# A change to a kernel

A Trainium2 kernel in raw Bass for eight cores. Each change is traced through the code before it is run; then its result is given, and at the end why.

## The inputs

From the reference program:

~~~python
kernel_name = 'mk_dlrm_tower_d1_rec_r8_1a91f6'
~~~

The reference program's inputs, by name, type and shape, before any split over the cores:

~~~text
dense_ctx: float32 [2048, 16]
ids: int32 [2048, 32]
tbl_0: float32 [1000, 256]
tbl_1: float32 [12500, 256]
tbl_2: float32 [1250, 256]
tbl_3: float32 [12500, 256]
tbl_4: float32 [1000, 256]
tbl_5: float32 [1000, 256]
tbl_6: float32 [1000, 256]
tbl_7: float32 [1000, 256]
tbl_8: float32 [12500, 256]
tbl_9: float32 [1250, 256]
tbl_10: float32 [1000, 256]
tbl_11: float32 [1250, 256]
tbl_12: float32 [1000, 256]
tbl_13: float32 [1250, 256]
tbl_14: float32 [1250, 256]
tbl_15: float32 [12500, 256]
tbl_16: float32 [1250, 256]
tbl_17: float32 [12500, 256]
tbl_18: float32 [1250, 256]
tbl_19: float32 [1250, 256]
tbl_20: float32 [12500, 256]
tbl_21: float32 [1000, 256]
tbl_22: float32 [12500, 256]
tbl_23: float32 [12500, 256]
tbl_24: float32 [1250, 256]
tbl_25: float32 [1000, 256]
tbl_26: float32 [1250, 256]
tbl_27: float32 [1250, 256]
tbl_28: float32 [1250, 256]
tbl_29: float32 [1000, 256]
tbl_30: float32 [1000, 256]
tbl_31: float32 [1000, 256]
W_top1: float32 [512, 512]
b_top1: float32 [512]
W_top2: float32 [512, 256]
b_top2: float32 [256]
W_top3: float32 [256, 1]
~~~

## The kernel

This version passes the check below.

~~~python
from contextlib import ExitStack
import concourse.bass as bass
from concourse import mybir
from concourse.alu_op_type import AluOpType as ALU
NCORES = 8
P = 128
NFIELD = 32
NDIM = 256
NCHUNK = NDIM // P
NDENSE = 16
NSLOT = P // NFIELD
NPAIR = NFIELD * (NFIELD - 1) // 2
NCLASS = 2
NROW = NFIELD // NCLASS
SKEW = NFIELD + NCLASS
RUN = SKEW // 2
NPICK = P
SIZES = (16, 16, 16, 8, 8)
PARTS = ((0, 1), (2,), (3,), (4,))
PAIR = 2 * NFIELD
UNIT = 2
SINGLES = 2
ROUND = 4
RING = 16
AHEAD = 4
LOAD_BEHIND = (0, 2, 4, 6)
NHID = (4, 512, 256)
BATCH_BEFORE_DOTS = {"pick": 2}
BATCH_AFTER_DOTS = {"turn": 0, "features": 4}
LATE_BATCH_BEFORE_DOTS = {"pick": 2, "features": 7}
LATE_BATCH_AFTER_DOTS = {"turn": 0}
PART_BEFORE_DOTS = {"score": 12}
PART_AFTER_DOTS = {"layer1a": 4, "layer1b": 6, "flip": 8, "layer2": 10, "layer3": 14}
TILED_BEFORE_DOTS = {"score": 10}
TILED_AFTER_DOTS = {"layer1a": 4, "layer1b": 4, "flip": 6, "layer2": 8, "layer3": 12}
def pair_rows():
    rows = []
    for start in range(0, (NPAIR + NDENSE) // NCLASS, NPICK):
        for a in range(NCLASS):
            for feature in range(start, start + NPICK):
                n, k = divmod(feature, RUN)
                row, field = divmod(SKEW * n + k + 1, NFIELD)
                i, j = sorted((NCLASS * row + a, field))
                rows.append(NPAIR + n if i == j else i * (NFIELD - 1) - i * (i - 1) // 2 + j - i - 1)
    return rows
def batches():
    return [(sum(SIZES[:b]), n) for b, n in enumerate(SIZES)]
def part_ranges():
    starts = [first for first, n in batches()]
    return [(starts[p[0]], sum(SIZES[b] for b in p)) for p in PARTS]
def plan(ngroup):
    sizes = [UNIT] * ((ngroup - SINGLES) // UNIT) + [1] * SINGLES
    units = [(sum(sizes[:u]), n) for u, n in enumerate(sizes)]
    rounds = [(first, ROUND) for first in range(0, ngroup - ROUND, ROUND)] + [(ngroup - ROUND, ROUND - 1), (ngroup - 1, 1)]
    ends = [first + n for first, n in batches()]
    part_ends = [first + n for first, n in part_ranges()]
    last, last_part = len(ends) - 1, len(part_ends) - 1
    def stages_at(unit, of_batch, of_late_batch, of_part, of_tiled_part):
        first, n = unit
        at = [(stage, b) for b in range(last)
              for stage, after in (of_batch if b < last - 1 else of_late_batch).items()
              if first < ends[b] + after <= first + n]
        at += [(stage, p) for p in range(last_part - 1)
               for stage, after in (of_part if len(PARTS[p]) > 1 else of_tiled_part).items()
               if first < part_ends[p] + after <= first + n]
        return at
    stages = []
    for u, unit in enumerate(units):
        stages.append(("rows", u))
        stages += stages_at(unit, BATCH_BEFORE_DOTS, LATE_BATCH_BEFORE_DOTS, PART_BEFORE_DOTS,
                            TILED_BEFORE_DOTS)
        stages += [("dots", w) for w in (u - 1, u) if w >= 0 and (sum(units[w]) in ends) == (w == u)]
        stages += stages_at(unit, BATCH_AFTER_DOTS, LATE_BATCH_AFTER_DOTS, PART_AFTER_DOTS,
                            TILED_AFTER_DOTS)
    stages.append(("finish", last_part))
    return units, rounds, stages
def dlrm_tower(nc, early, table, consts, out):
    fp32 = mybir.dt.float32
    int32 = mybir.dt.int32
    uint32 = mybir.dt.uint32
    ACT = mybir.ActivationFunctionType
    ngroup = early.shape[1] - P - 1
    units, rounds, stages = plan(ngroup)
    batch = batches()
    nbatch, nunit = len(batch), len(units)
    last = nbatch - 1
    K1, nhid1, nhid2 = NHID
    M1 = nhid1 // P
    NHALF = K1 // NCLASS
    assert NHALF == 2 and NROW == NDENSE
    part = part_ranges()
    npart = len(part)
    last_part = npart - 1
    part_of = {b: p for p, of in enumerate(PARTS) for b in of}
    samples = [n * NSLOT for first, n in part]
    tiles = [P // n for n in samples]
    outs1 = [nhid1 // t for t in tiles]
    outs2 = [nhid2 // t for t in tiles]
    assert all(n * t == P for n, t in zip(samples, tiles))
    NXP = 2
    HALF_ROWS = NROW // NHALF
    unit_of_end = {first + n: u for u, (first, n) in enumerate(units)}
    round_ending = {unit_of_end[first + n]: r for r, (first, n) in enumerate(rounds)}
    round_of = {g: r for r, (first, n) in enumerate(rounds) for g in range(first, first + n)}
    batch_of = {g: b for b, (first, n) in enumerate(batch) for g in range(first, first + n)}
    ctx = ExitStack()
    with ctx:
        def sb(name, shape, dt=fp32):
            return ctx.enter_context(nc.sbuf_tensor(name, shape, dt))
        def pb(name, shape):
            return ctx.enter_context(nc.psum_tensor(name, shape, fp32))
        def sem(name):
            return ctx.enter_context(nc.semaphore(name))
        early_sb = sb("early_sb", [P, ngroup + 1 + P], int32)
        places_sb = early_sb[:, 0:ngroup + 1]
        ident = early_sb[:, ngroup + 1:].bitcast(fp32)
        row_of = sb("row_of", [P, ngroup], int32)
        rows = sb("rows", [P, ngroup, NDIM])
        rows_t = sb("rows_t", [P, RING, NCHUNK, P])
        dots = [sb(f"dots{b}", [P, NROW, NFIELD]) for b in range(nbatch)]
        square = [sb(f"square{b}", [P, 1 + NROW * SKEW]) for b in range(nbatch)]
        feat = sb("feat", [P, nbatch, NROW * RUN])
        consts_sb = sb("consts_sb", list(consts.shape))
        ncap = 1 + nbatch * NROW
        small_sizes = sorted({n for n in samples if n < P})
        widths = [ncap, M1, nhid2, nhid2, K1 * nhid1, M1 * nhid2]
        for n in small_sizes:
            widths += [nhid1 * n // P, nhid2 * n // P, nhid2 * n // P, n]
        starts = [sum(widths[:i]) for i in range(len(widths) + 1)]
        fields = [consts_sb[:, left:right] for left, right in zip(starts, starts[1:])]
        cap_dense, bias1_t, bias2, weight3, w1_flat, w2_flat = fields[0:6]
        small_parts = {n: fields[6 + 4 * i:10 + 4 * i] for i, n in enumerate(small_sizes)}
        w1_sb = w1_flat.rearrange("p (k n) -> p k n", n=nhid1)
        w2_sb = w2_flat.rearrange("p (k n) -> p k n", n=nhid2)
        feat_t = sb("feat_t", [P, K1, ngroup * NSLOT])
        sum1 = [sb(f"sum1_{p}", [P, outs1[p]]) for p in range(npart)]
        hid1 = [sb(f"hid1_{p}", [P, outs1[p]]) for p in range(npart)]
        weighed = [sb(f"weighed{p}", [P, outs2[p]]) for p in range(npart)]
        part_score = sb("part_score", [P, npart])
        y_row = sb("y_row", [1, ngroup * NSLOT])
        xp = [pb(f"xp{i}", [P, UNIT, NCHUNK, P]) for i in range(NXP)]
        gp = [pb(f"gp{i}", [P, ROUND * P]) for i in range(2)]
        mlp = [pb(f"mlp{i}", [P, nhid1]) for i in range(4)]
        early_loaded = sem("early_loaded")
        consts_loaded = sem("consts_loaded")
        row_of_ready = sem("row_of_ready")
        gathered = [sem(f"gathered{u}") for u in range(nunit)]
        transposed = sem("transposed")
        rows_t_act = sem("rows_t_act")
        rows_t_dve = sem("rows_t_dve")
        multiplied = sem("multiplied")
        dots_act = sem("dots_act")
        dots_dve = sem("dots_dve")
        turned = sem("turned")
        feat_ready = sem("feat_ready")
        first_ready = sem("first_ready")
        feat_transposed = sem("feat_transposed")
        feat_t_ready = sem("feat_t_ready")
        layer1_done = sem("layer1_done")
        sum1_ready = sem("sum1_ready")
        flipped = sem("flipped")
        hid1_ready = sem("hid1_ready")
        layer2_done = sem("layer2_done")
        part_score_ready = sem("part_score_ready")
        layer3_done = sem("layer3_done")
        y_ready = sem("y_ready")
        y_stored = sem("y_stored")
        def features_psum(b, h):
            return (xp[0][:, 0, 0, :], mlp[3][:, 0:P])[h] if b == last else mlp[1 + 2 * h][:, 0:P]
        def layer1_psum(p):
            return gp[0][:, 0:outs1[p]] if p == last_part else mlp[0][:, 0:outs1[p]]
        def flip_psum(p):
            return xp[0][:, 0, 0, 0:outs1[p]] if p == last_part else mlp[1][:, 0:outs1[p]]
        def layer2_psum(p):
            return xp[1][:, 0, 0, 0:outs2[p]] if p == last_part else mlp[2][:, 0:outs2[p]]
        def layer3_psum(p):
            return gp[1][0:1, 0:samples[p]] if p == last_part else mlp[3][0:1, 0:samples[p]]
        def sample_range(first, n):
            return slice(first * NSLOT, (first + n) * NSLOT)
        def rows_t_taken(engine, u):
            if u % 2 == 0:
                engine.wait_ge(rows_t_act, u // 2 + 1)
            else:
                engine.wait_ge(rows_t_dve, u // 2 + 1)
        def rows_t_at(u):
            first, n = units[u]
            return rows_t[:, first % RING:first % RING + n, :, :]
        def round_dots(r, slot):
            q = slice(NFIELD * slot, NFIELD * (slot + 1))
            first, n = rounds[r]
            b = batch_of[first]
            start = first - batch[b][0]
            block = gp[r % 2][q, 0:n * P].rearrange("p (g f) -> p g f", f=P)[:, :, q]
            return dots[b][q, start:start + n, :], block
        def rounds_upto(b):
            return sum(batch_of[first] <= b for first, n in rounds)
        def y_place(p):
            return y_row[0:1, sample_range(*part[p])]
        block = ctx.enter_context(nc.Block())
        @block.sync
        def _(sp):
            sp.dma_start(early_sb[:, :], early).then_inc(early_loaded, 16)
            for i, u in enumerate(LOAD_BEHIND):
                part = slice(i * P // len(LOAD_BEHIND), (i + 1) * P // len(LOAD_BEHIND))
                sp.wait_ge(gathered[u], 16 * units[u][1])
                sp.dma_start(consts_sb[part, :], consts[part, :]).then_inc(consts_loaded, 16)
            sp.wait_ge(y_ready, npart)
            sp.dma_start(out.rearrange("b w -> w b"), y_row[:, :]).then_inc(y_stored, 16)
            sp.wait_ge(y_stored, 16)
        @block.gpsimd
        def _(pool):
            pool.wait_ge(row_of_ready, 1)
            for u, (first, n) in enumerate(units):
                if u >= AHEAD:
                    pool.wait_ge(transposed, u - AHEAD + 1)
                for g in range(first, first + n):
                    pool.indirect_dma_start(
                        out=rows[:, g, :], out_offset=None, in_=table[:, :],
                        in_offset=bass.IndirectOffsetOnAxis(ap=row_of[:, g:g + 1].bitcast(uint32), axis=0),
                    ).then_inc(gathered[u], 16)
        @block.tensor
        def _(pe):
            def transpose_rows(u):
                first, n = units[u]
                pe.wait_ge(gathered[u], 16 * n)
                if u >= NXP:
                    rows_t_taken(pe, u - NXP)
                for h in range(n):
                    for c in range(NCHUNK):
                        done = nc.tensor.transpose(xp[u % NXP][:, h, c, :], rows[:, first + h, c * P:(c + 1) * P],
                                                   ident[:, :])
                done.then_inc(transposed, 1)
            def multiply_rows(u):
                first, n = units[u]
                rows_t_taken(pe, u)
                r = round_of[first]
                start = rounds[r][0]
                if first == start and r >= 2:
                    pe.wait_ge(dots_act, r - 1)
                    pe.wait_ge(dots_dve, r - 1)
                for g in range(first, first + n):
                    step = PAIR if batch_of[g] == last else P
                    for c in range(NCHUNK):
                        for q in range(0, P, step):
                            x = rows_t[:, g % RING, c, q:q + step]
                            at = (g - start) * P + q
                            done = nc.tensor.matmul(gp[r % 2][q:q + step, at:at + step], x, x,
                                                    start=(c == 0), stop=(c == NCHUNK - 1))
                if u in round_ending:
                    done.then_inc(multiplied, 1)
            def transpose_features(b, h):
                pe.wait_ge(feat_ready, b * NHALF + h + 1)
                pe.wait_ge(first_ready, b * NHALF + h + 1)
                if h == 0 and b > 0:
                    pe.wait_ge(feat_t_ready, b * NHALF)
                if h == 0 and b < last and part_of[b] > 0:
                    pe.wait_ge(y_ready, part_of[b])
                nc.tensor.transpose(features_psum(b, h), feat[:, b, h * NPICK:(h + 1) * NPICK],
                                    ident[:, :]).then_inc(feat_transposed, 1)
            def layer1_chunk(p, k):
                if k % NCLASS == 0:
                    pe.wait_ge(feat_t_ready, PARTS[p][-1] * NHALF + k // NCLASS + 1)
                n = samples[p]
                for j in range(tiles[p]):
                    done = nc.tensor.matmul(layer1_psum(p)[j * n:(j + 1) * n, :], feat_t[:, k, sample_range(*part[p])],
                                            w1_sb[:, k, j * outs1[p]:(j + 1) * outs1[p]],
                                            start=(k == 0), stop=(k == K1 - 1))
                if k == K1 - 1:
                    done.then_inc(layer1_done, 1)
            def flip(p):
                pe.wait_ge(sum1_ready, p + 1)
                for c in range(outs1[p] // P):
                    at = slice(c * P, (c + 1) * P)
                    done = nc.tensor.transpose(flip_psum(p)[:, at], sum1[p][:, at], ident[:, :])
                done.then_inc(flipped, 1)
            def layer2_bias(p):
                n = samples[p]
                for j in range(tiles[p]):
                    q = j * n
                    nc.tensor.matmul(layer2_psum(p)[q:q + n, :], ident[:, q:q + 1].broadcast_to([P, n]),
                                     bias2 if n == P else small_parts[n][1], start=True, stop=False)
            def layer2_chunks(p, chunks):
                n = samples[p]
                if 0 in chunks:
                    pe.wait_ge(hid1_ready, p + 1)
                for k in chunks:
                    had, c = divmod(k, M1 // tiles[p])
                    for j in range(tiles[p]):
                        done = nc.tensor.matmul(layer2_psum(p)[j * n:(j + 1) * n, :],
                                                hid1[p][:, c * P + had * n:c * P + (had + 1) * n],
                                                w2_sb[:, k, j * outs2[p]:(j + 1) * outs2[p]],
                                                start=False, stop=(k == M1 - 1))
                if M1 - 1 in chunks:
                    done.then_inc(layer2_done, 1)
            def layer3(p):
                pe.wait_ge(part_score_ready, p + 1)
                n = samples[p]
                nc.tensor.matmul(layer3_psum(p), part_score[:, p:p + 1], ident[:, :] if n == P else small_parts[n][3],
                                 start=True, stop=True).then_inc(layer3_done, 1)
            def finish(p):
                before = p - 1
                for k in range(K1):
                    layer1_chunk(before, k)
                for h in range(NHALF):
                    transpose_features(last, h)
                flip(before)
                for k in range(K1):
                    layer1_chunk(p, k)
                layer2_bias(before)
                layer2_chunks(before, range(0, M1 // 2))
                flip(p)
                layer2_bias(p)
                layer2_chunks(before, range(M1 // 2, M1))
                layer2_chunks(p, range(M1))
                layer3(before)
                layer3(p)
            pe.wait_ge(early_loaded, 16)
            for stage, at in stages:
                if stage == "rows":
                    transpose_rows(at)
                elif stage == "dots":
                    multiply_rows(at)
                elif stage == "features":
                    if at == 0:
                        pe.wait_ge(consts_loaded, 16 * len(LOAD_BEHIND))
                    for h in range(NHALF):
                        transpose_features(at, h)
                elif stage == "layer1a":
                    for k in range(0, K1 // 2):
                        layer1_chunk(at, k)
                elif stage == "layer1b":
                    for k in range(K1 // 2, K1):
                        layer1_chunk(at, k)
                elif stage == "flip":
                    flip(at)
                elif stage == "layer2":
                    layer2_bias(at)
                    layer2_chunks(at, range(M1))
                elif stage == "layer3":
                    layer3(at)
                elif stage == "finish":
                    finish(at)
        @block.scalar
        def _(act):
            def take_rows_t(u):
                if u % 2 == 0:
                    n = units[u][1]
                    act.wait_ge(transposed, u + 1)
                    nc.scalar.copy(rows_t_at(u), xp[u % NXP][:, 0:n, :, :]).then_inc(rows_t_act, 1)
            def take_dots(u):
                if u in round_ending:
                    r = round_ending[u]
                    act.wait_ge(multiplied, r + 1)
                    for slot in (0, 1):
                        done = nc.scalar.copy(*round_dots(r, slot))
                    done.then_inc(dots_act, 1)
            def pick(b):
                skewed = square[b][:, 2:2 + (NROW - 1) * SKEW].rearrange("p (r s) -> p r s", s=SKEW)
                run = feat[:, b, :].rearrange("p (r k) -> p r k", k=RUN)
                for h in range(NHALF):
                    act.wait_ge(turned, b * NHALF + h + 1)
                    r = slice(h * HALF_ROWS, min((h + 1) * HALF_ROWS, NROW - 1))
                    nc.scalar.copy(run[:, r, 1:], skewed[:, r, 0:RUN - 1]).then_inc(feat_ready, 1)
            def take_flip(p):
                act.wait_ge(flipped, p + 1)
                if samples[p] == P:
                    for c in range(M1):
                        at = slice(c * P, (c + 1) * P)
                        done = nc.scalar.activation(hid1[p][:, at], flip_psum(p)[:, at], ACT.Relu,
                                                    bias=bias1_t[:, c:c + 1])
                else:
                    done = nc.scalar.activation(hid1[p][:, :], flip_psum(p), ACT.Relu)
                done.then_inc(hid1_ready, 1)
            def take_layer3(p):
                act.wait_ge(layer3_done, p + 1)
                nc.scalar.copy(y_place(p), layer3_psum(p)).then_inc(y_ready, 1)
            def finish(p):
                pick(last)
                take_flip(p - 1)
                take_flip(p)
                take_layer3(p - 1)
                take_layer3(p)
            for stage, at in stages:
                if stage == "rows":
                    take_rows_t(at)
                elif stage == "dots":
                    take_dots(at)
                elif stage == "pick":
                    pick(at)
                elif stage == "flip":
                    take_flip(at)
                elif stage == "layer3":
                    take_layer3(at)
                elif stage == "finish":
                    finish(at)
        @block.vector
        def _(dve):
            def take_rows_t(u):
                if u % 2 == 1:
                    n = units[u][1]
                    dve.wait_ge(transposed, u + 1)
                    nc.vector.tensor_copy(rows_t_at(u), xp[u % NXP][:, 0:n, :, :]).then_inc(rows_t_dve, 1)
            def take_dots(u):
                if u in round_ending:
                    r = round_ending[u]
                    dve.wait_ge(multiplied, r + 1)
                    for slot in (2, 3):
                        done = nc.vector.tensor_copy(*round_dots(r, slot))
                    done.then_inc(dots_dve, 1)
            def turn(b):
                dve.wait_ge(dots_act, rounds_upto(b))
                dve.wait_ge(dots_dve, rounds_upto(b))
                if b == 0:
                    dve.wait_ge(consts_loaded, 16 * len(LOAD_BEHIND))
                for h in range(NHALF):
                    i = slice(h * NFIELD // NHALF, (h + 1) * NFIELD // NHALF)
                    nc.vector.transpose(
                        square[b][:, i.start * NROW:i.stop * NROW].rearrange("p (i g) -> p i g", g=NROW),
                        dots[b][:, :, i].rearrange("p g i -> p i g")).then_inc(turned, 1)
                skewed = square[b][:, 1:].rearrange("p (r s) -> p r s", s=SKEW)
                run = feat[:, b, :].rearrange("p (r k) -> p r k", k=RUN)
                for h in range(NHALF):
                    dve.wait_ge(turned, b * NHALF + h + 1)
                    r = slice(h * HALF_ROWS, (h + 1) * HALF_ROWS)
                    at = 1 + b * NROW
                    nc.vector.scalar_tensor_tensor(run[:, r, 0], skewed[:, r, 0], cap_dense[:, 0:1],
                                                   cap_dense[:, at + r.start:at + r.stop],
                                                   ALU.min, ALU.add).then_inc(first_ready, 1)
            def take_features(b, h):
                n = batch[b][1]
                dve.wait_ge(feat_transposed, b * NHALF + h + 1)
                mine = feat_t[:, h * NCLASS:(h + 1) * NCLASS, sample_range(*batch[b])]
                every = features_psum(b, h).rearrange("p (s a g) -> p a s g", a=NCLASS, g=NROW)
                nc.vector.tensor_copy(mine.rearrange("p a (s g) -> p a s g", g=n),
                                      every[:, :, :, 0:n]).then_inc(feat_t_ready, 1)
            def take_layer1(p):
                dve.wait_ge(layer1_done, p + 1)
                if samples[p] == P:
                    done = nc.vector.tensor_copy(sum1[p][:, :], layer1_psum(p))
                else:
                    done = nc.vector.tensor_tensor(sum1[p][:, :], layer1_psum(p), small_parts[samples[p]][0], ALU.add)
                done.then_inc(sum1_ready, 1)
            def take_score(p):
                dve.wait_ge(layer2_done, p + 1)
                nc.vector.scalar_tensor_tensor(weighed[p][:, :], layer2_psum(p), 0.0,
                                               weight3 if samples[p] == P else small_parts[samples[p]][2],
                                               ALU.max, ALU.mult,
                                               accum_out=part_score[:, p:p + 1]).then_inc(part_score_ready, 1)
            def finish(p):
                turn(last)
                take_layer1(p - 1)
                for h in range(NHALF):
                    take_features(last, h)
                take_layer1(p)
                take_score(p - 1)
                take_score(p)
            dve.wait_ge(early_loaded, 16)
            nc.vector.tensor_tensor(row_of[:, :], places_sb[:, 0:ngroup],
                                    places_sb[:, ngroup:].broadcast_to([P, ngroup]), ALU.add).then_inc(row_of_ready, 1)
            for b, (first, n) in enumerate(batch):
                if n < NROW:
                    nc.vector.memset(dots[b][:, n:, :], 0.0)
            for stage, at in stages:
                if stage == "rows":
                    take_rows_t(at)
                elif stage == "dots":
                    take_dots(at)
                elif stage == "turn":
                    turn(at)
                elif stage == "features":
                    for h in range(NHALF):
                        take_features(at, h)
                elif stage == "layer1b":
                    take_layer1(at)
                elif stage == "score":
                    take_score(at)
                elif stage == "finish":
                    finish(at)
def kernel(**inputs):
    import numpy as np
    import concourse.bacc as bacc
    from concourse.bass_utils import run_bass_kernel_spmd
    x = {name: np.asarray(a) for name, a in inputs.items()}
    tables = [x[f"tbl_{n}"] for n in range(NFIELD)]
    samples = x["ids"].shape[0] // NCORES
    groups = batches()
    starts = np.cumsum([0] + [t.shape[0] for t in tables[:-1]]).astype(np.int32)
    def by_partition(a):
        return np.ascontiguousarray(a.reshape(-1, P, a.shape[1]).transpose(1, 0, 2))
    b1, b2, w3 = x["b_top1"], x["b_top2"], x["W_top3"]
    small = [b1.reshape(-1, P).T, np.tile(b2.reshape(1, -1), (P, 1)), np.tile(w3.reshape(1, -1), (P, 1))]
    tiled = []
    for s in sorted({n * NSLOT for first, n in part_ranges() if n * NSLOT < P}):
        tiles = P // s
        tiled += [np.repeat(a.reshape(tiles, -1), s, axis=0) for a in (b1, b2, w3)]
        tiled.append(np.tile(np.eye(s, dtype=np.float32), (tiles, 1)))
    table = np.concatenate(tables, axis=0)
    shared = [np.concatenate(small, axis=1).astype(np.float32)]
    shared += [by_partition(a).reshape(P, -1) for a in (x["W_top1"][pair_rows()], x["W_top2"])]
    eye = np.eye(P, dtype=np.float32).view(np.int32)
    in_maps = []
    for c in range(NCORES):
        ids, dense = [], np.zeros((NSLOT, NCLASS, NROW, 1 + len(groups) * NDENSE), np.float32)
        dense[:, 0, :, 0] = np.finfo(np.float32).max
        for b, (first, n) in enumerate(groups):
            own = slice(c * samples + first * NSLOT, c * samples + (first + n) * NSLOT)
            ids.append(x["ids"][own].reshape(NSLOT, n, NFIELD).transpose(0, 2, 1).reshape(P, n))
            dense[:, 1, 0:n, 1 + b * NDENSE:1 + (b + 1) * NDENSE] = x["dense_ctx"][own].reshape(NSLOT, n, NDENSE)
        places = np.concatenate(ids + [np.tile(starts, NSLOT)[:, None]], axis=1)
        in_maps.append({"early": np.concatenate([places, eye], axis=1), "table": table,
                        "consts": np.concatenate([dense.reshape(P, -1), *shared, *tiled], axis=1)})
    nc = bacc.Bacc("TRN2", target_bir_lowering=False, num_devices=NCORES)
    aps = {name: nc.dram_tensor(name, a.shape, mybir.dt.from_np(a.dtype), kind="ExternalInput").ap()
           for name, a in in_maps[0].items()}
    out = nc.dram_tensor("y", (samples, 1), mybir.dt.float32, kind="ExternalOutput").ap()
    dlrm_tower(nc, aps["early"], aps["table"], aps["consts"], out)
    r = run_bass_kernel_spmd(nc, in_maps, core_ids=list(range(NCORES)))
    return np.concatenate([r.results[c]["y"] for c in range(NCORES)], axis=0)
~~~

## The check

Each version is built for the chip and then run in the instruction-level simulator with its race detector on. The run must end, and the outputs must be finite and agree with the reference within bounds. A version can fail by a data race, a semaphore race, a deadlock, NaN or inf, wrong values, a read of memory that it has not written, or a refusal by the build. The simulator fills memory that was never written with NaN and refuses most reads of bytes that still belong to an earlier tile.

## Change 1, to the kernel above

~~~diff
--- before.py
+++ after.py
@@ -20,7 +20,7 @@
 PAIR = 2 * NFIELD
 UNIT = 2
 SINGLES = 2
-ROUND = 4
+ROUND = 8
 RING = 16
 AHEAD = 4
 LOAD_BEHIND = (0, 2, 4, 6)
@@ -51,7 +51,8 @@
 def plan(ngroup):
     sizes = [UNIT] * ((ngroup - SINGLES) // UNIT) + [1] * SINGLES
     units = [(sum(sizes[:u]), n) for u, n in enumerate(sizes)]
-    rounds = [(first, ROUND) for first in range(0, ngroup - ROUND, ROUND)] + [(ngroup - ROUND, ROUND - 1), (ngroup - 1, 1)]
+    rounds = [(first, ROUND) for first in range(0, ngroup - ROUND, ROUND)]
+    rounds += [(ngroup - 8, 4), (ngroup - 4, 3), (ngroup - 1, 1)]
     ends = [first + n for first, n in batches()]
     part_ends = [first + n for first, n in part_ranges()]
     last, last_part = len(ends) - 1, len(part_ends) - 1
@@ -140,7 +141,7 @@
         y_row = sb("y_row", [1, ngroup * NSLOT])
         xp = [pb(f"xp{i}", [P, UNIT, NCHUNK, P]) for i in range(NXP)]
         gp = [pb(f"gp{i}", [P, ROUND * P]) for i in range(2)]
-        mlp = [pb(f"mlp{i}", [P, nhid1]) for i in range(4)]
+        mlp = [pb(f"mlp{i}", [P, nhid1]) for i in range(2)]
         early_loaded = sem("early_loaded")
         consts_loaded = sem("consts_loaded")
         row_of_ready = sem("row_of_ready")
@@ -166,15 +167,15 @@
         y_ready = sem("y_ready")
         y_stored = sem("y_stored")
         def features_psum(b, h):
-            return (xp[0][:, 0, 0, :], mlp[3][:, 0:P])[h] if b == last else mlp[1 + 2 * h][:, 0:P]
+            return xp[0][:, 0, 0, :] if b == last and h == 0 else mlp[1][:, h * P:(h + 1) * P]
         def layer1_psum(p):
             return gp[0][:, 0:outs1[p]] if p == last_part else mlp[0][:, 0:outs1[p]]
         def flip_psum(p):
-            return xp[0][:, 0, 0, 0:outs1[p]] if p == last_part else mlp[1][:, 0:outs1[p]]
+            return xp[0][:, 0, 0, 0:outs1[p]] if p == last_part else mlp[0][:, 0:outs1[p]]
         def layer2_psum(p):
-            return xp[1][:, 0, 0, 0:outs2[p]] if p == last_part else mlp[2][:, 0:outs2[p]]
+            return xp[1][:, 0, 0, 0:outs2[p]] if p == last_part else mlp[1][:, NHALF * P:NHALF * P + outs2[p]]
         def layer3_psum(p):
-            return gp[1][0:1, 0:samples[p]] if p == last_part else mlp[3][0:1, 0:samples[p]]
+            return gp[1][0:1, 0:samples[p]] if p == last_part else mlp[0][0:1, 0:samples[p]]
         def sample_range(first, n):
             return slice(first * NSLOT, (first + n) * NSLOT)
         def rows_t_taken(engine, u):
@@ -253,13 +254,13 @@
                 pe.wait_ge(first_ready, b * NHALF + h + 1)
                 if h == 0 and b > 0:
                     pe.wait_ge(feat_t_ready, b * NHALF)
-                if h == 0 and b < last and part_of[b] > 0:
-                    pe.wait_ge(y_ready, part_of[b])
                 nc.tensor.transpose(features_psum(b, h), feat[:, b, h * NPICK:(h + 1) * NPICK],
                                     ident[:, :]).then_inc(feat_transposed, 1)
             def layer1_chunk(p, k):
                 if k % NCLASS == 0:
                     pe.wait_ge(feat_t_ready, PARTS[p][-1] * NHALF + k // NCLASS + 1)
+                if k == 0 and 0 < p < last_part:
+                    pe.wait_ge(y_ready, p)
                 n = samples[p]
                 for j in range(tiles[p]):
                     done = nc.tensor.matmul(layer1_psum(p)[j * n:(j + 1) * n, :], feat_t[:, k, sample_range(*part[p])],
~~~

### Trace

1. The diff, hunk by hunk.
- `ROUND` goes 4 to 8, so each `gp` becomes [128, 1024] fp32, 4 KiB per partition.
- `rounds` gets new tail entries (56,4), (60,3), (63,1).
- `mlp` goes from four tensors to two.
- `features_psum`: both halves go to `mlp[1]`, columns `h*P:(h+1)*P`. For the last batch, h=0 stays in `xp[0]` and h=1 uses `mlp[1]`.
- `flip_psum` and `layer3_psum` (p < 3) move to `mlp[0]`, and `layer2_psum` to `mlp[1]` from column 256.
- The `y_ready` wait leaves `transpose_features` and reappears in `layer1_chunk` at k=0 for 0 < p < 3.

2. PSUM space. `xp` is 2 × (2·2·128·4 = 2048 B) = 2 banks, `gp` 2 × 4096 B = 4 banks, `mlp` 2 × 2048 B = 2 banks. The total is exactly 8 banks, 16 KiB. It fits, with nothing left over.

3. Rounds. ngroup = 64. `range(0, 56, 8)` gives starts 0,8,...,48, so rounds 0..6; round 7 is (56,4), 8 is (60,3), 9 is (63,1). The groups are covered once. The batch ends 16,32,48,56,64 are all round ends, so no round spans two batches. Unit ends are 2,4,...,62,63,64, so every `unit_of_end[first + n]` lookup exists (8,...,56,60,63,64). Round 8 starts at unit 30 and ends at unit 31; round 9 is unit 32. `rounds_upto` is 2,4,6,7,10, which matches what `turn` must wait for. This closes.

4. Does a product cross a bank? `at = (g - start) * P + q` puts four 128-column groups in each 2 KiB bank, so group 3 ends at 512 and group 4 starts there. No matmul crosses. Each pair c=0, c=1 is issued back to back with `start=(c == 0)`, so another region's start cannot fall inside an open sum. In the last batch the 64-wide tiles likewise finish one by one.

5. Evacuating an 8-group round. `gp[r % 2][q, 0:n * P]` with n=8 reads [32, 8, 32] across two banks. The Trainium skill's errata page says a single instruction may read multiple PSUM banks. ACT takes slots 0,1 and DVE slots 2,3, which are different quadrants. PE refills `gp[r % 2]` after `dots_act` and `dots_dve` reach r-1, that is after round r-2 is copied. First such wait: r=2, value 1. Middle: r=5, value 4. Last: r=9, value 8. Each increment sits in an earlier stage on ACT and DVE, so there is no cycle. The ring is untouched in effect: writing rows of unit u follows `transposed >= u+1`, and PE's stage order puts unit u-8's products before that transpose.

6. Tail use of `gp`. Part 3's layer1 uses `gp[0]`, last filled by round 8. It waits `feat_t_ready`, which follows `turn(4)` with both dots semaphores at 10. `layer3(3)` uses `gp[1]`, last filled by round 9, under the same ordering. This closes.

7. `mlp[0]` now holds layer1, flip and layer3 of parts 0..2. Stage points: part 0 runs layer1a at 36, layer1b 38, flip 40, layer2 42, score 44, layer3 46. Part 1 runs layer1 at 52, flip 54, layer2 56, score 58, layer3 60. Part 2 runs in `finish`.
`flip(p)` waits `sum1_ready >= p+1`, so DVE has read layer1. `layer3(p)` comes after PE waited `hid1_ready` and `part_score_ready`, so ACT has read the flip. Layer1 of part 1 waits `y_ready >= 1`, and of part 2 `y_ready >= 2`, so ACT has copied the earlier score. ACT issues those copies at stages 46 and 60, before PE's waits at 52 and in `finish`. No write between 36 and 38 touches `mlp[0]`, so the open layer1 sum is safe. The moved wait closes.

8. `mlp[1]`, layer2 against features. Could a feature transpose clear an open layer2 group's bits? In the main stages `layer2_bias` and all `layer2_chunks` are consecutive on PE. In `finish`, `transpose_features(4, 1)` precedes `layer2_bias(2)`, and later interleaved work goes to `xp[0]`, `xp[1]` or `gp`. No clear falls inside a sum.
Reads: `layer2(0)` is read by DVE before PE passes `part_score_ready` at 46, and features(2) come at 52. `layer2(1)` is read before 60, and features(3) come at 63. `layer2(2)` follows part 3's layer1, which waited `feat_t_ready >= 10`. Between stages this closes too.

9. `mlp[1]`, the two halves of one batch. For b < 4, h=0 lands in columns 0..127 and h=1 in columns 128..255, both in one 2 KiB bank and in all four quadrants. For b=0, PE writes h=0 and increments `feat_transposed` to 1. DVE's `take_features(0, 0)` waits for 1 and then reads `mlp[1][:, 0:128]`.
PE's next instruction is the h=1 transpose. What holds it until that read ends?
Its waits are `feat_ready >= 2` (ACT's `pick`) and `first_ready >= 2` (DVE's `turn`). The `feat_t_ready` wait is guarded by `if h == 0 and b > 0`, so h=1 never waits for it.

10. Could `first_ready` order it indirectly? `turn(0)` is at stage 16 and `take_features(0, ·)` at stage 20 on the same DVE queue. Both `first_ready` increments precede the read, so they prove nothing about it. `feat_ready` for h=1 comes from ACT's pick at 18 and depends only on `turned`. Both are normally already met, so h=1 follows h=0 directly, just as DVE is released to read. The same happens for b=1 (values 3 and 4), b=2 and b=3.

11. Do the disjoint columns make it safe? The Trainium skill's PSUM page says two engines on one bank × quadrant at once raise `PSUM_COLLISION`, whether the same bytes or disjoint columns, and that the chip neither arbitrates nor stalls. Before the change the halves were `mlp[1]` and `mlp[3]`, two banks, so PE's h=1 write could run beside DVE's h=0 read. For b=4, h=0 stays in `xp[0]` and h=1 is in `mlp[1]`, so that batch is clean.

12. Weighing. Space, rounds, `y_ready`, accumulation bits and cross-stage reuse all close. The one open fault is PE's h=1 feature transpose into `mlp[1]` with no order against DVE's read of h=0 in the same bank and quadrants, first met at batch 0. The bytes do not overlap, so values would stay right if nothing looked at banks; a detector that counts bank conflicts should report this one. The forecast is a PSUM bank conflict, a data race.

Verdict before the run: it fails with a data race (chance of passing: 27 in 100).

### Result

The version failed with a data race.

~~~text
PsumBankConflict: PSUM bank conflict (core 0): DVE READ(mlp1) and the earlier PE WRITE(mlp1) both use PSUM bank 7, partitions 0-31, and nothing orders them: the earlier instruction is PE instruction #78 and engine DVE is only synchronized with PE instructions through #77.
Prior Instruction I-402 :  PE Matmult wait:S[first_ready]>=2 out=[dt.float32@mlp1_set+128:[[512, 128], [1, 128]]] in=[dt.float32@early_sb_set+65:[[193, 128], [1, 128]], dt.float32@feat_set+128:[[1360, 128], [1, 128]]] start_tensor_calc=True stop_tensor_calc=True is_transpose=True tile_size=(128, 128) tile_position=(0, 0)  update:S[feat_transposed]++1
Current Instruction I-981 : DVE TensorCopy wait:S[feat_transposed]>=1 out=[dt.float32@feat_t_set:[[1024, 128], [256, 2], [1, 64]]] in=[dt.float32@mlp1_set:[[512, 128], [16, 2], [32, 4], [1, 16]]]  update:S[feat_t_ready]++1
~~~

## Trying a fix

Step 9 found it: I-402 is batch 0's h=1 transpose into `mlp1` from column 128, I-981 the DVE read of h=0, synchronized with PE only through #77. With the wait placed on PE, the repair must hold every h=1 transpose until `take_features(b, 0)` has raised `feat_t_ready` to `b * NHALF + 1`.

~~~diff
--- before.py
+++ after.py
@@ -253,6 +253,6 @@
                 pe.wait_ge(feat_ready, b * NHALF + h + 1)
                 pe.wait_ge(first_ready, b * NHALF + h + 1)
-                if h == 0 and b > 0:
-                    pe.wait_ge(feat_t_ready, b * NHALF)
+                if b + h > 0:
+                    pe.wait_ge(feat_t_ready, b * NHALF + h)
                 nc.tensor.transpose(features_psum(b, h), feat[:, b, h * NPICK:(h + 1) * NPICK],
                                     ident[:, :]).then_inc(feat_transposed, 1)
~~~

Each h=1 transpose now follows the read of h=0, so PE and DVE no longer meet in that bank. The new risk is a deadlock: DVE's h=0 read needs only the h=0 transpose and earlier stages, and in `finish` its `take_layer1(2)` needs products PE has already issued. The last batch waits for 9, which is reachable. Layer 2, flip and score reuse of both `mlp` banks stays ordered by existing waits, so a hidden second fault is unlikely. Chance of passing: 90 in 100.

The patched version passed the check.

The pass confirms that the wait orders each shared-bank pair without a deadlock; the patched version was not run on a chip. It cures the fault but adds more order than needed: "must hold every h=1 transpose" is false for the last batch, whose h=0 lies in `xp[0]`, so its wait for 9 could be exempted. PE's second transpose can no longer overlap DVE's read of the first half.

## Why change 1 failed

Before the change `features_psum` returned `mlp[1 + 2 * h][:, 0:P]` for every batch below `last`, two tensors in two banks, and that separation protected the reads in `take_features`.

The rule comes from the message and the Trainium skill's PSUM page: two engines on one bank and quadrant at the same time collide even at disjoint columns. The page gives error 1004 and mostly wrong reads, so a chip is harmed whenever the accesses overlap; not run.

The trace in hindsight. The trace's forecast was right. Steps 9 to 11 decided it and hold: the missing order for h=1, the two indirect waits ruled out, and the bank rule for disjoint columns.

Step 12 is false in "values would stay right if nothing looked at banks": by the page cited in step 11, colliding readers mostly get wrong data on the chip.

Step 4 is false in "In the last batch the 64-wide tiles likewise finish one by one": `for q in range(0, P, step)` is the innermost loop, so both tiles get their c=0 product before either gets c=1, and both sums are open at once. They are safe because q=0 and q=64 write different quadrants; the step's conclusion stands.

The patched version's pass supports the simulator-side closings on space, rounds and the moved `y_ready` wait, since the patch changes only the feature wait; it settles nothing about the chip.

To carry over. When PSUM outputs from separate tensors are packed into one 2 KiB bank, check that any two accesses to that bank and quadrant by different engines are ordered, reads against reads included, even at disjoint columns.
